# A change to a kernel

A Trainium2 kernel in raw Bass. Each change is traced through the code before it is run; then its result is given, and at the end why.

## The inputs

From the reference program:

~~~python
kernel_name = 'mk_flamingo_gated_d1_seqx_r4_95759a'
_drawn_inputs = setup_inputs
def setup_inputs(seed: int=0):
    np.random.seed(seed)
    _w = jnp.asarray
    def _rec_inputs():
        import jax
        import jax.numpy as jnp
        _rk = jax.random.key(seed)
        x = 7.22e-05 + 1 * jax.random.normal(jax.random.fold_in(_rk, 1), (16, 128, 512), jnp.float32)
        _lenS = 128 - jax.random.randint(jax.random.fold_in(_rk, 7), (16,), 0, max(1, 128 // 4) + 1, jnp.int32)
        _lenS2 = 128 - jax.random.randint(jax.random.fold_in(_rk, 8), (16,), 0, max(1, 128 // 4) + 1, jnp.int32)
        _ctx_2048P = jax.random.normal(jax.random.fold_in(_rk, 11), (16, 16, 512), jnp.float32)
        _ctx_2048c = jax.random.dirichlet(jax.random.fold_in(_rk, 511), 0.3 * jnp.ones((16,), jnp.float32), (16, 128))
        _ctx_2048t = jnp.einsum('bsk,bkd->bsd', _ctx_2048c, _ctx_2048P)
        _ctx_2048t = _ctx_2048t * jax.lax.rsqrt(jnp.mean(jnp.square(_ctx_2048t)) + 1e-12) * 0.953939
        ctx_2048 = 4.13588e-05 + 0.999923 * (_ctx_2048t + 0.3 * jax.random.normal(jax.random.fold_in(_rk, 611), (16, 128, 512), jnp.float32))
        _g = jax.random.normal(jax.random.fold_in(_rk, 9001), (2, 1), jnp.float32)
        _g = jnp.sign(_g) * jnp.maximum(jnp.abs(_g), 1.0) + (_g == 0) * 1.0
        g_xattn = _g[0]
        g_ffn = _g[1]
        return (x, ctx_2048, g_xattn, g_ffn)
    x, ctx_2048, g_xattn, g_ffn = _rec_inputs()
    def _L0_xattn_setup():
        import jax, jax.numpy as jnp
        import numpy as np
        N_HEAD = 8
        key = jax.random.key(seed)
        k1, k2, k3 = jax.random.split(key, 3)
        b, d, m = (4, 256, 512)
        c, n = (256, 512)
        q = jax.random.normal(k1, (b, d, m), dtype=jnp.float32)
        k = jax.random.normal(k2, (d // d * b, d, n), dtype=jnp.float32).reshape(b, d, n)
        v = jax.random.normal(k3, (b, c, n), dtype=jnp.float32)
        return {'q': q, 'k': k, 'v': v}
    _L0_xattn_all = _L0_xattn_setup()
    _L0_xattn_in = {k: v for k, v in _L0_xattn_all.items() if k in ()}
    del _L0_xattn_all
    def _L0_ffn_setup():
        import jax, jax.numpy as jnp
        import numpy as np
        B, S, H, E = (4, 512, 512, 8)
        key = jax.random.key(seed)
        k_x, k_wg, k_w, k_b = jax.random.split(key, 4)
        x = jax.random.normal(k_x, (B, S, H), dtype=jnp.float32)
        wg = jax.random.normal(k_wg, (H, E), dtype=jnp.float32) * (1.0 / np.sqrt(H))
        W = jax.random.normal(k_w, (E, H, H), dtype=jnp.float32) * (1.0 / np.sqrt(H))
        b = jax.random.normal(k_b, (E, H), dtype=jnp.float32) * 0.01
        return {'x': x, 'wg': wg, 'W': W, 'b': b}
    _L0_ffn_all = _L0_ffn_setup()
    _L0_ffn_in = {k: v for k, v in _L0_ffn_all.items() if k in ('wg', 'W', 'b')}
    del _L0_ffn_all
    return {'x': x, 'ctx_2048': ctx_2048, 'g_xattn': g_xattn, 'g_ffn': g_ffn, 'L0_ffn_wg': _L0_ffn_in['wg'], 'L0_ffn_W': _L0_ffn_in['W'], 'L0_ffn_b': _L0_ffn_in['b']}
def setup_inputs(seed=0):
    import zlib
    import numpy as np
    out = dict(_drawn_inputs(seed))
    spreads = {}
    factors = {'L0_ffn_b': 8.0}
    for name, (base, spread) in spreads.items():
        noise = np.random.default_rng([zlib.crc32(name.encode()), seed]).standard_normal(out[name].shape)
        drawn = base * np.exp(spread * noise) if base else spread * noise
        out[name] = jnp.asarray(drawn.astype(out[name].dtype))
    for name, factor in factors.items():
        out[name] = (out[name] * factor).astype(out[name].dtype)
    return out
~~~

## The kernel

This version passes the check below. Parts that the changes do not touch are left out, as marked.

~~~python
import concourse.bass as bass
from concourse import mybir
from contextlib import ExitStack
F32, BF16, I32, U32 = mybir.dt.float32, mybir.dt.bfloat16, mybir.dt.int32, mybir.dt.uint32
ALU = mybir.AluOpType
ACT = mybir.ActivationFunctionType
AX = mybir.AxisListType
NB, ROWS, DM = 16, 128, 512
NH, DH = 8, 16
NG, NJ = 2, 4
NC = DM // 128
STEPS = NG * NC
NP = 3
TERMS = 6
KS = TERMS * DH
KA = 128
EPS = 1e-5
NE = 8
NT = NB * ROWS
CAP = NT
TILE, ENTRY = 128, 32
NSLOT = NT // TILE + NE - 1
GROUPS = ((0, 8), (8, 12), (12, 14), (14, 16))
ROUTED = (9, 13, 15, None)
EARLY = -(-(14 * ROWS - (TILE - 1) * NE) // TILE)
PHASES = ((2, 0, EARLY), (3, EARLY, NSLOT - EARLY))
NONE = 2 * NT
REC = 2 * DM
NREC = 4
MAGIC = 1.5 * 2.0 ** 23
RING_FIRST, RING_BATCH = 33, 34
DVE_BATCH, POOL_BATCH = 2, 15
def phase_of(s):
    return next(n for n, (_, first, slots) in enumerate(PHASES) if first <= s < first + slots)
class Batch:
    def __init__(self, i, p):
        self.i, self.p = i + p // 2, p % 2
        self.b = self.i * 2 + self.p
    def known(self, b):
        return isinstance(self.b, int) and self.b == b
    def plus(self, n):
        return Batch(self.i, self.p + n) if n >= 0 else Batch(self.i - 1, self.p + n + 2)
class Chain:
    def __init__(self, eng, sem):
        self.eng, self.sem, self.base, self.n = eng, sem, 0, 0
    def add(self, op):
        op.then_inc(self.sem, 1)
        self.n += 1
    def settle(self):
        self.eng.wait_ge(self.sem, self.base + self.n)
def wait(eng, sem, value):
    if not isinstance(value, int) or value > 0:
        eng.wait_ge(sem, value)
def stand_alone(eng):
    eng.nop(nofuse=True)
class Turns:
    def __init__(self, base):
        self.base = base
        self.odd = base if isinstance(base, int) else RING_FIRST
    def at(self, n):
        return self.base + n
    def slot(self, n):
        return (self.odd + n) % 2
    def free(self, n):
        return self.base + (n - 1)
def ring_of(B):
    return Turns(B.b * RING_BATCH + RING_FIRST)
def build(nc, x_rows, x_perm, k_perm, v_t, w_t, wg_t, bias, g_attn, g_ffn, out):
    ctx = ExitStack()
    with ctx:
        def sb(name, shape, dt=F32):
            return ctx.enter_context(nc.sbuf_tensor(name, shape, dt))
        def sem(name):
            return ctx.enter_context(nc.semaphore(name))
        parts_dram = nc.dram_tensor("parts_dram", [NB, 2, NP, ROWS, DM], BF16, kind="Internal").ap()
        recs_dram = nc.dram_tensor("recs_dram", [NT, REC], F32, kind="Internal").ap()
        table_dram = nc.dram_tensor("table_dram", [NE * CAP, 2], I32, kind="Internal").ap()
# ... lines 78 to 163 left out
        ps_scores = ctx.enter_context(nc.psum_tensor("ps_scores", [128, 2, 2, DM], F32))
        ps_ring = ctx.enter_context(nc.psum_tensor("ps_ring", [128, 2, DM], F32))
        ps_pv = ctx.enter_context(nc.psum_tensor("ps_pv", [128, NG, DM], F32))
        ps_y = ps_scores[:, 0]
        ps_xt = ps_scores[:, 1]
        consts_in = sem("consts_in")
        table_set = sem("table_set")
# ... lines 171 to 199 left out
        onehot_ready, dest_ready, gate_ready = sem("onehot_ready"), sem("dest_ready"), sem("gate_ready")
# ... lines 201 to 203 left out
        tokens_in, cols_ready = sem("tokens_in"), sem("cols_ready")
        rec_in = [sem(f"rec_in{r}") for r in range(NREC)]
        f_xt_full, f_xt_ready = sem("f_xt_full"), sem("f_xt_ready")
        y_full, y_ready = sem("y_full"), sem("y_ready")
        y_stored = [sem(f"y_stored{r}") for r in range(NREC)]
        STACK_CONSTS, VALUE_CONSTS = 2, 3
        DVE_CONSTS = 20
        BIAS_CLEAR = VALUE_CONSTS + 7
        POOL_CONSTS = 14
# ... lines 213 to 215 left out
        def rounds(eng, emit, after_first=None):
            for n in range(2):
                emit(Batch(n // 2, n % 2), n > 0, False, True, True)
            start = after_first() if after_first else None
            with eng.Fori(1, 4) as i:
                for p in range(2):
                    B = Batch(i, p)
                    if start is not None:
                        start[0].base, start[0].n = (i - 1) * (2 * start[2]) + (start[1] + p * start[2]), 0
                    emit(B, True, True, True, True)
                    if start is not None:
                        assert start[0].n == start[2], (start[0].n, start[2])
            if start is not None:
                start[0].base, start[0].n = start[1] + 6 * start[2], 0
            for n in range(8, NB):
                emit(Batch(n // 2, n % 2), True, True, n + 1 < NB, n + 3 < NB)
# ... lines 232 to 245 left out
            def load_residual(B):
                wait(sp, x1_done, B.b)
                if not isinstance(B.b, int):
                    stand_alone(sp)
                sp.dma_start(x_in[:], x_rows[bass.ds(B.b, 1)].rearrange("o p m -> (o p) m")).then_inc(x_loaded, 16)
# ... lines 251 to 265 left out
            def load_weights(B):
                n = NC * NE * DM // NB
                for piece in range(2):
                    sp.dma_start(w_sb[:].rearrange("p c e n -> p (c e n)")[:, bass.ds(B.b * (2 * n) + piece * n, n)],
                                 w_t[bass.ds(B.b * 2 + piece, 1)].rearrange("o p n -> (o p) n")).then_inc(w_loaded, 16)
            def store_record(B):
                sp.wait_ge(xn2_ready, B.b + 1)
                stand_alone(sp)
                sp.dma_start(recs_dram[bass.ds(B.b * ROWS, ROWS)], rec[:, B.p]).then_inc(rec_out[B.p], 16)
# ... lines 275 to 313 left out
        def _(pool):
# ... lines 315 to 350 left out
            def rstd1(B):
                wait(pool, qn_ready, B.b)
                rstd(B, ln1_stats, mv1, rs1, ln1_rstd, float(DH))
            def rstd2(B):
                wait(pool, xn2_ready, B.b)
                rstd(B, ln2_stats, mv2, rs2, ln2_rstd, 1.0)
            def copy_values(B):
                pool.wait_ge(v_loaded, B.b * 16 + 16)
                wait(pool, pv_done, (B.b - 1) * STEPS)
                stand_alone(pool)
                chain.add(nc.gpsimd.tensor_copy(v_ones[:, B.p, :, 0, :, 0:DH], v_in[:, :, 0]))
                nc.gpsimd.tensor_copy(v_ones[:, B.p, :, 1, :, DH:2 * DH], v_in[:, :, 1]).then_inc(v_ready, 1)
            def rests(B):
                for n, (s, src) in enumerate(((1, k_in), (0, qn))):
                    pool.wait_ge(high_cast, B.b * 2 + (n + 1))
                    wait(pool, low_ready, B.b * 2)
                    nc.gpsimd.tensor_tensor(resid[:, s], src[:], parts[:, s, 0], ALU.subtract).then_inc(rest_ready, 1)
# ... lines 368 to 374 left out
            def add_attention(B):
                pool.wait_ge(high_read, B.b + 1)
                chain.add(nc.gpsimd.tensor_tensor(num[:], low_num[:], high_num[:], ALU.add))
                chain.settle()
                pool.wait_ge(recip_ready, B.b + 1)
                pool.wait_ge(x_loaded, B.b * 16 + 16)
                wait(pool, rec_out[B.p], B.i * 16)
                if not isinstance(B.b, int):
                    stand_alone(pool)
                chain.add(nc.gpsimd.tensor_tensor(num[:], num[:], den[:], ALU.mult))
                chain.settle()
                nc.gpsimd.tensor_tensor(rec[:, B.p, DM:2 * DM], num[:], x_in[:], ALU.add).then_inc(x1_done, 1)
            def split_maxima(B, g):
                if g == 1:
                    pool.wait_ge(ring_free, ring_of(B).at(1 if B.known(NB - 1) else 2))
                else:
                    pool.wait_ge(ring_free, start_turns.at(18) if B.known(0) else ring_of(B.plus(-1)).at(19))
                stand_alone(pool)
                chain.add(nc.gpsimd.tensor_copy(shift_parts[:, g, 0], shift[:, g]))
                chain.settle()
                chain.add(nc.gpsimd.tensor_tensor(shift_rest[:, g], shift[:, g], shift_parts[:, g, 0], ALU.subtract))
                chain.settle()
                if not isinstance(B.b, int):
                    stand_alone(pool)
                chain.add(nc.gpsimd.tensor_copy(shift_parts[:, g, 1], shift_rest[:, g]))
                chain.settle()
                nc.gpsimd.tensor_tensor(shift_parts[:, g, 2], shift_rest[:, g], shift_parts[:, g, 1],
                                        ALU.subtract).then_inc(shift_ready, 1)
            def load_shift(B, g):
                pool.wait_ge(shift_ready, B.b * 2 + (g + 1))
                stand_alone(pool)
                for t in range(NP):
                    pool.dma_start(q_stack[KS + t:KS + t + 1, B.p, g].rearrange("o j (c m) -> o (j c) m", c=NC),
                                 shift_parts[:, g, t]).then_inc(shift_in[g], 16)
            def store_tokens(first, last):
                for b in range(first, last):
                    pool.indirect_dma_start(table_dram, bass.IndirectOffsetOnAxis(ap=dest_i[:, b:b + 1], axis=0),
                                            entries[:, b], None).then_inc(table_out, 16)
            def spread_sums(B, g):
                pool.wait_ge(inverted, B.b * 2 + (g + 1))
                if g == 0:
                    wait(pool, recip_ready, B.b)
                stand_alone(pool)
                to = 0 if g == 0 else DH
                nc.gpsimd.tensor_copy(recip_turned[:].rearrange("p (t c) -> p t c", c=32)[:, :, to:to + DH],
                                      recip[:, g].unsqueeze(2).to_broadcast([128, DM // 32, DH])).then_inc(spread, 1)
            def read_slots(phase):
                pool.wait_ge(slots_ready, phase + 1)
                pool.wait_ge(table_out, 16 * GROUPS[PHASES[phase][0]][1])
                if phase > 0:
                    pool.wait_ge(cols_ready, phase)
                    chain.add(nc.gpsimd.iota(slot_tokens[:].rearrange("p q o -> p (q o)"), [[0, 64]], base=NONE,
                                             channel_multiplier=0))
                    chain.settle()
                pool.indirect_dma_start(slot_tokens[:].rearrange("p q o -> p (q o)"), None, table_blocks,
                                        bass.IndirectOffsetOnAxis(ap=slot_block[:, 0:1], axis=0),
                                        bounds_check=NE * CAP // ENTRY - 1, oob_is_err=False).then_inc(tokens_in, 16)
            def split_bias():
                pool.wait_ge(bias_in, 16 * 3)
                chain.add(nc.gpsimd.tensor_copy(bias_parts[:], bias_rows[:]))
                chain.settle()
                chain.add(nc.gpsimd.tensor_tensor(bias_rows[:], bias_rows[:], bias_parts[:], ALU.subtract))
                chain.settle()
                chain.add(nc.gpsimd.tensor_copy(bias_mid[:], bias_rows[:]))
                chain.settle()
                chain.add(nc.gpsimd.tensor_copy(bias_parts[32:64], bias_mid[32:64]))
                chain.settle()
                nc.gpsimd.tensor_tensor(bias_parts[64:128], bias_rows[64:128], bias_mid[64:128],
                                        ALU.subtract).then_inc(bias_split, 1)
                pool.wait_ge(bias_split, 1)
            def records_stored(batches):
                for p in range(2):
                    pool.wait_ge(rec_out[p], 16 * batches // 2)
            def gather(s):
                phase, r = phase_of(s), s % NREC
                wait(pool, y_ready, s - (NREC - 1))
                group, first, _ = PHASES[phase]
                stored, col = GROUPS[group][1] * ROWS, s - first
                pool.indirect_dma_start(recs_in[r], None, recs_dram[0:stored],
                                        bass.IndirectOffsetOnAxis(ap=token_cols[:, phase, col:col + 1], axis=0),
                                        bounds_check=stored - 1, oob_is_err=False).then_inc(rec_in[r], 16)
            def scatter(s):
                phase, r = phase_of(s), s % NREC
                col = s - PHASES[phase][1]
                pool.wait_ge(y_ready, s + 1)
                pool.indirect_dma_start(out, bass.IndirectOffsetOnAxis(ap=token_cols[:, phase, col:col + 1], axis=0),
                                        y_out[r], None,
                                        bounds_check=NT - 1, oob_is_err=False).then_inc(y_stored[r], 16)
            for n in range(3):
                B = Batch(n // 2, n % 2)
# ... lines 465 to 467 left out
                if n == 0:
                    pool.wait_ge(dve_const, VALUE_CONSTS)
                    copy_values(B)
            split_maxima(Batch(0, 0), 0)
            load_shift(Batch(0, 0), 0)
            def emit(B, prev, prev2, nxt, prep):
                if prep:
                    rstd1(B.plus(3))
                split_maxima(B, 1)
                load_shift(B, 1)
                if prev:
                    spread_sums(B.plus(-1), 1)
                    add_attention(B.plus(-1))
                if prep:
                    rests(B.plus(3))
                if prev:
                    rstd2(B.plus(-1))
                if B.known(ROUTED[0]):
                    pool.wait_ge(table_set, 16)
                    pool.wait_ge(dest_ready, 1)
                    store_tokens(0, 4)
                if B.known(ROUTED[1]):
                    pool.wait_ge(dest_ready, 2)
                    store_tokens(*GROUPS[1])
                if B.known(ROUTED[2]):
                    pool.wait_ge(dest_ready, 3)
                    store_tokens(*GROUPS[2])
                    read_slots(0)
                    records_stored(GROUPS[2][1])
                    pool.wait_ge(cols_ready, 1)
                    for s in range(NREC):
                        gather(s)
                if nxt:
                    split_maxima(B.plus(1), 0)
                    load_shift(B.plus(1), 0)
                if prep:
                    lows(B.plus(3))
                if nxt:
                    copy_values(B.plus(1))
                spread_sums(B, 0)
                if B.known(ROUTED[0]):
                    store_tokens(4, 8)
                if B.known(1):
                    split_bias()
            rounds(pool, emit, lambda: (chain, chain.n, POOL_BATCH))
            last = Batch(7, 1)
            spread_sums(last, 1)
            rstd2(last)
            for s in range(NSLOT):
                if s == 3:
                    pool.wait_ge(dest_ready, 4)
                    store_tokens(*GROUPS[3])
                    read_slots(1)
                if s + NREC == EARLY:
                    pool.wait_ge(cols_ready, 2)
                    records_stored(NB)
                scatter(s)
                if s + NREC < NSLOT:
                    gather(s + NREC)
            for r in range(NREC):
                pool.wait_ge(y_stored[r], 16 * len(range(r, NSLOT, NREC)))
        @block.scalar
        def _(act):
            act.wait_ge(consts_in, 16 * 3)
            nc.scalar.activation(gates[:, 2:4], gates[:, 0:2], ACT.Tanh).then_inc(gates_ready, 1)
            def norm1(B):
                act.wait_ge(ln1_rstd, B.b + 1)
                wait(act, rest_ready, B.b * 2)
                nc.scalar.activation(qn[:], xp_in[:], ACT.Identity, bias=rs1[:, 2:3], scale=rs1[:, 1:2]).then_inc(qn_ready, 1)
            def norm2(B):
                act.wait_ge(ln2_rstd, B.b + 1)
                nc.scalar.activation(rec[:, B.p, 0:DM], rec[:, B.p, DM:2 * DM], ACT.Identity, bias=rs2[:, 2:3],
                                     scale=rs2[:, 1:2]).then_inc(xn2_ready, 1)
            def take_rows(B):
                act.wait_ge(rows_full, B.b + 1)
                nc.scalar.copy(xt[:].rearrange("p c n -> p (c n)"), rows_bank).then_inc(rows_taken, 1)
            def cast_high(B, s):
                src, ready, value = ((qn, qn_ready, B.b + 1), (k_in, xk_in, B.b * 32 + 32))[s]
                act.wait_ge(ready, value)
                wait(act, parts_out, B.b * 16)
                nc.scalar.copy(parts[:, s, 0], src[:]).then_inc(high_cast, 1)
            def cast_mid(B):
                for n, s in enumerate((1, 0)):
                    act.wait_ge(rest_ready, B.b * 2 + (n + 1))
                    nc.scalar.copy(parts[:, s, 1], resid[:, s]).then_inc(mid_cast, 1)
            def read_low(B):
                act.wait_ge(pv_done, B.b * STEPS + NC)
                wait(act, x1_done, B.b)
                nc.scalar.mul(low_num[:], ps_pv[:, 0], low_gate[:]).then_inc(low_read, 1)
            def read_high(B):
                act.wait_ge(high_turned, B.b + 1)
                nc.scalar.mul(high_num[:], ps_pv[:, 1], high_gate[:]).then_inc(high_read, 1)
            def exp_gates(group):
                first, end = GROUPS[group]
                act.wait_ge(top_ready, group + 1)
                nc.scalar.activation(gate_exp[:, first:end], below_top[:, first:end], ACT.Exp).then_inc(gate_summed, 1)
            def evacuate(s, bank):
                act.wait_ge(f_xt_full, s + 1)
                wait(act, y_full, s - 1)
                nc.scalar.copy(f_xt[:, s % 2].rearrange("p c n -> p (c n)"), bank).then_inc(f_xt_ready, 1)
            def exps(B, k):
                for jp in range(2):
                    act.wait_ge(scores_ready, B.b * (2 * STEPS) + (2 * k + jp + 1))
                    if jp == 0:
                        wait(act, pv_done, B.b * STEPS + (k - 1))
                    nc.scalar.activation(probs[:, k % 2, 2 * jp:2 * jp + 2], ps_scores[:, jp], ACT.Exp).then_inc(exp_done, 1)
            for n in range(3):
                B = Batch(n // 2, n % 2)
# ... lines 576 to 594 left out
                            exp_gates(group)
                    if k == (5 if B.known(NB - 1) else 4) and prev:
                        norm2(B.plus(-1))
                    if k == 5:
                        read_low(B)
                    if k == 7 and prev:
                        take_rows(B.plus(-1))
            rounds(act, emit)
            read_high(Batch(7, 1))
            for s in range(NSLOT):
                if s == 3:
                    norm2(Batch(7, 1))
                    take_rows(Batch(7, 1))
                if s == 4:
                    exp_gates(3)
                evacuate(s, ps_xt[:, s % 2])
        @block.vector
        def _(dve):
            chain = Chain(dve, dve_chain)
            first_steps = [lambda: nc.vector.memset(stacks[KS:KA, 0].rearrange("p s g j m -> p (s g j m)"), 0.0),
                           lambda: nc.vector.memset(stacks[KS:KS + NP, 0, 1].rearrange("p g j m -> p (g j m)"), 1.0),
                           lambda: nc.vector.memset(v_ones[:].rearrange("p a c g j d -> p (a c g j d)"), 1.0)]
            steps = [lambda: nc.vector.memset(low_half[:], 0.0)]
            steps += [lambda j=j: nc.vector.memset(low_half[32 * j:32 * j + DH], 1.0) for j in range(NJ)]
            steps += [lambda: nc.vector.tensor_scalar(high_half[:], low_half[:], -1.0, 1.0, ALU.mult, ALU.add),
                      lambda: nc.vector.memset(bias_rows[:], 0.0),
# ... lines 621 to 628 left out
            def set_constants(steps, first):
                for n, step in enumerate(steps):
                    step().then_inc(dve_const, 1)
                    dve.wait_ge(dve_const, first + n + 1)
            def maximum(u, n, k, c):
                g, j = divmod(k, NJ)
                dve.wait_ge(ring_full, u.at(n + 1))
                nc.vector.tensor_reduce(neg_max[:, g, j, c:c + 1], ps_ring[:, u.slot(n)], AX.X, ALU.max,
                                        negate=True).then_inc(ring_free, 1)
            def take_maxima(B, u, n, g):
                dve.wait_ge(ring_full, u.at(n + 1))
                wait(dve, shift_in[g], B.b * 48)
                nc.vector.tensor_copy(shift[:, g], ps_ring[0:NJ * NC, u.slot(n), 0:128]).then_inc(ring_free, 1)
            def stats1(B):
                dve.wait_ge(xk_in, B.b * 32 + 32)
                chain.add(nc.vector.bn_stats(st1[:], xp_in[:]))
            def mean1(B):
                chain.settle()
                stand_alone(dve)
                nc.vector.bn_aggr(mv1[:], st1[:]).then_inc(ln1_stats, 1)
# ... lines 649 to 654 left out
            def invert_sums(B, g):
                dve.wait_ge((low_turned, high_turned)[g], B.b + 1)
                wait(dve, spread, B.b * 2 + (g - 1))
                at = DH if g == 0 else 0
                nc.vector.reciprocal(recip[:, g], den_turned[:, g].rearrange("p (t c) -> p t c", c=32)[:, :, at]
                                     ).then_inc(inverted, 1)
            def turn_back(B):
                dve.wait_ge(spread, B.b * 2 + 2)
                wait(dve, x1_done, B.b)
                nc.vector.transpose(den[:], recip_turned[:]).then_inc(recip_ready, 1)
            def stats2(B):
                dve.wait_ge(x1_done, B.b + 1)
                chain.add(nc.vector.bn_stats(st2[:], rec[:, B.p, DM:2 * DM]))
            def mean2(B):
                chain.settle()
                stand_alone(dve)
                nc.vector.bn_aggr(mv2[:], st2[:]).then_inc(ln2_stats, 1)
            def take_logits(B):
                dve.wait_ge(logits_full, B.b + 1)
                nc.vector.tensor_copy(logits[:, bass.ds(B.b, 1)].rearrange("p o e -> p (o e)"),
                                      rows_bank[:, 0:NE]).then_inc(logits_taken, 1)
            def wide(ap, n, e):
                return ap.unsqueeze(2).to_broadcast([128, n, e])
            def each(ap, n):
                return ap.unsqueeze(1).to_broadcast([128, n, NE])
            def find_experts(group):
                first, end = GROUPS[group]
                n, of = end - first, slice(first, end)
                dve.wait_ge(logits_taken, end)
                chain.add(nc.vector.tensor_reduce(top[:, of], logits[:, of], AX.X, ALU.max))
                chain.settle()
                chain.add(nc.vector.tensor_tensor(equal[:, of], logits[:, of], wide(top[:, of], n, NE), ALU.is_equal))
                nc.vector.tensor_tensor(below_top[:, of], logits[:, of], wide(top[:, of], n, NE),
                                        ALU.subtract).then_inc(top_ready, 1)
                chain.settle()
                chain.add(nc.vector.tensor_tensor(equal[:, of], equal[:, of], each(expert_rank[:], n), ALU.mult))
                chain.settle()
                chain.add(nc.vector.tensor_reduce(best[:, of], equal[:, of], AX.X, ALU.max))
                chain.settle()
                nc.vector.tensor_tensor(onehot[:, of], each(expert_rank[:], n), wide(best[:, of], n, NE),
                                        ALU.is_equal).then_inc(onehot_ready, 1)
            def take_ranks(group, bank):
                first, end = GROUPS[group]
                n, of = end - first, slice(first, end)
                dve.wait_ge(ranks_full, group + 1)
                chain.add(nc.vector.tensor_tensor(place[:, of], bank[:, 0:n * NE].rearrange("p (b e) -> p b e", e=NE),
                                                  each(count[:], n), ALU.add))
                chain.settle()
                chain.add(nc.vector.tensor_tensor(count[:], count[:], bank[:, n * NE:(n + 1) * NE], ALU.add))
                chain.settle()
                nc.vector.tensor_tensor(place[:, of], place[:, of], onehot[:, of], ALU.mult).then_inc(ranks_taken, 1)
                dve.wait_ge(ranks_taken, group + 1)
                chain.add(nc.vector.reduce_sum(dest_f[:, of], place[:, of], AX.X))
            def find_gates(group):
                of = slice(*GROUPS[group])
                dve.wait_ge(gate_summed, group + 1)
                chain.add(nc.vector.reduce_sum(gate_sum[:, of], gate_exp[:, of], AX.X))
                chain.settle()
                chain.add(nc.vector.reciprocal(gate_inv[:, of], gate_sum[:, of]))
                chain.settle()
                chain.add(nc.vector.tensor_scalar(entries[:, of, 1].bitcast(F32), gate_inv[:, of], gates[:, 3:4], None,
                                                  ALU.mult))
                chain.settle()
                nc.vector.tensor_copy(dest_i[:, of], dest_f[:, of]).then_inc(dest_ready, 1)
            def count_tiles(phase):
                full = -(TILE - 1) / 2 if phase == 0 else (TILE - 1) / 2
                chain.add(nc.vector.scalar_tensor_tensor(counts_n[:], expert_iota[:], -float(CAP), count[:], ALU.mult,
                                                         ALU.add))
                chain.settle()
                chain.add(nc.vector.tensor_scalar(counts_n[:], counts_n[:], full, 1.0 / TILE, ALU.add, ALU.mult))
                chain.settle()
                chain.add(nc.vector.tensor_scalar(counts_n[:], counts_n[:], MAGIC, None, ALU.add))
                chain.settle()
                chain.add(nc.vector.scalar_tensor_tensor(tiles[:], counts_n[:], MAGIC, taken[:, 0:NE], ALU.subtract,
                                                         ALU.subtract))
                chain.settle()
                chain.add(nc.vector.tensor_tensor(tri[:], up_to[:], tiles[:].unsqueeze(1).to_broadcast([128, NE, NE]),
                                                  ALU.mult))
                chain.settle()
                chain.add(nc.vector.reduce_sum(ends[:], tri[:], AX.X))
                chain.settle()
                chain.add(nc.vector.tensor_scalar(passed[:], ends[:], slot_iota[:], None, ALU.is_le))
            def find_blocks(phase):
                chain.add(nc.vector.tensor_tensor(skip[:], taken[:, 1:NE + 1], taken[:, 0:NE], ALU.subtract))
                chain.settle()
                chain.add(nc.vector.scalar_tensor_tensor(skip[:], skip[:], float(CAP // TILE), tiles[:], ALU.add,
                                                         ALU.subtract))
                chain.settle()
                chain.add(nc.vector.tensor_tensor(skip[:], skip[:], passed[:], ALU.mult))
                chain.settle()
                chain.add(nc.vector.reduce_sum(slot_f[:, 1:2], skip[:], AX.X))
                chain.settle()
                chain.add(nc.vector.scalar_tensor_tensor(slot_f[:, 1:2], slot_f[:, 1:2], taken[:, 0:1], slot_iota[:],
                                                         ALU.add, ALU.add))
                chain.settle()
                wait(dve, tokens_in, 16 * phase)
                nc.vector.scalar_tensor_tensor(slot_block[:], slot_f[:, 1:2], float(TILE // ENTRY), part[:], ALU.mult,
                                               ALU.add).then_inc(slots_ready, 1)
            def name_experts(phase):
                chain.add(nc.vector.reduce_sum(slot_f[:, 0:1], passed[:], AX.X))
                chain.settle()
                chain.add(nc.vector.tensor_scalar(expert_wide[:], slot_f[:, 0:1].to_broadcast([128, 32]), float(NE - 1),
                                                  None, ALU.min))
                chain.settle()
                chain.add(nc.vector.transpose(expert_cols[:], expert_wide[:]))
                chain.settle()
                chain.add(nc.vector.tensor_copy(slot_expert[:, phase], expert_cols[:]))
                nc.vector.tensor_scalar(choose_bias[:, phase], expert_cols[:], slot_iota[:], None,
                                        ALU.is_equal).then_inc(expert_ready, 1)
            def take_tiles(phase):
                chain.add(nc.vector.tensor_tensor(skip[:], tiles[:], ends[:], ALU.subtract))
                chain.settle()
                chain.add(nc.vector.tensor_scalar(skip[:], skip[:], float(PHASES[phase][2]), 0.0, ALU.add, ALU.max))
                chain.settle()
                chain.add(nc.vector.tensor_tensor(skip[:], skip[:], tiles[:], ALU.min))
                chain.settle()
                chain.add(nc.vector.tensor_tensor(taken[:, 0:NE], taken[:, 0:NE], skip[:], ALU.add))
                chain.settle()
            def take_columns(phase):
                dve.wait_ge(tokens_in, 16 * (phase + 1))
                chain.add(nc.vector.transpose(token_cols[:, phase], slot_tokens[:, :, 0]))
                chain.settle()
                nc.vector.transpose(gate_cols[:, phase], slot_tokens[:, :, 1].bitcast(F32)).then_inc(cols_ready, 1)
            def combine(s, bank):
                phase, r = phase_of(s), s % NREC
                col = s - PHASES[phase][1]
                dve.wait_ge(y_full, s + 1)
                wait(dve, y_stored[r], s // NREC * 16)
                nc.vector.scalar_tensor_tensor(y_out[r], bank, gate_cols[:, phase, col:col + 1],
                                               recs_in[r][:, DM:2 * DM], ALU.mult, ALU.add).then_inc(y_ready, 1)
# ... lines 785 to 807 left out
            def emit(B, prev, prev2, nxt, prep):
                u, n = ring_of(B), 0
                for k in range(STEPS):
                    for c in range(NC):
# ... lines 812 to 838 left out
                            if at == (3, 3):
                                mean2(attended)
                        if at == (6, 2):
                            turn_sums(B, 0)
                        for group in range(2):
                            if B.known(ROUTED[group]):
                                if at == (1, 1):
                                    find_experts(group)
                                if at == (4, 0):
                                    take_ranks(group, ranks_bank)
                                if at == (5, 0):
                                    find_gates(group)
                        if B.known(ROUTED[2]):
                            if at == (1, 1):
                                find_experts(2)
                            if at == (2, 0):
                                take_ranks(2, ps_ring[:, 0])
                                count_tiles(0)
                                find_blocks(0)
                            if at == (3, 0):
                                find_gates(2)
                                name_experts(0)
                                take_tiles(0)
                            if at == (6, 3):
                                take_columns(0)
                        if at == (7, 1):
                            invert_sums(B, 0)
            rounds(dve, emit, lambda: (chain, chain.n, DVE_BATCH))
            def add_attention(B):
                dve.wait_ge(high_read, B.b + 1)
                chain.add(nc.vector.tensor_tensor(num[:], low_num[:], high_num[:], ALU.add))
                chain.settle()
                dve.wait_ge(recip_ready, B.b + 1)
                dve.wait_ge(x_loaded, B.b * 16 + 16)
                dve.wait_ge(rec_out[B.p], B.i * 16)
                chain.add(nc.vector.tensor_tensor(num[:], num[:], den[:], ALU.mult))
                chain.settle()
                chain.add(nc.vector.tensor_tensor(rec[:, B.p, DM:2 * DM], num[:], x_in[:], ALU.add))
                chain.settle()
                chain.add(nc.vector.bn_stats(st2[:], rec[:, B.p, DM:2 * DM]))
            last = Batch(7, 1)
            turn_sums(last, 1)
            invert_sums(last, 1)
            turn_back(last)
            take_logits(last.plus(-1))
            add_attention(last)
            mean2(last)
            for s in range(NSLOT):
                if s == 2:
                    take_logits(last)
                    find_experts(3)
                if s == 3:
                    take_ranks(3, ps_ring[:, 1])
                    find_gates(3)
                    count_tiles(1)
                    find_blocks(1)
                if s == 4:
                    name_experts(1)
                if s == 5:
                    take_columns(1)
                combine(s, ps_y[:, s % 2])
        @block.tensor
        def _(pe):
            def scores_for_max(B, u, n, k, chunks=range(NC)):
                g, j = divmod(k, NJ)
                if j == 0 and 0 in chunks:
                    pe.wait_ge(stack_in[B.p][g], B.i * (16 * 6) + 16 * 6)
                for c in chunks:
                    wait(pe, ring_free, u.free(n + c))
                    nc.tensor.matmul(ps_ring[:, u.slot(n + c)], q_stack[0:KS, B.p, g, j, c * 128:(c + 1) * 128],
                                     k_stack[0:KS, B.p, g, j], start=True, stop=True).then_inc(ring_full, 1)
            def turn_maxima(B, u, n, g):
                pe.wait_ge(ring_free, u.free(max(n, 1)))
                nc.tensor.transpose(ps_ring[0:NJ * NC, u.slot(n), 0:128], neg_max[:, g].rearrange("p j c -> p (j c)"),
                                    identity[:]).then_inc(ring_full, 1)
            def scores(B, k, jp):
                g, c = divmod(k, NC)
                if c == 0 and jp == 0:
                    pe.wait_ge(shift_in[g], B.b * 48 + 48)
                    if B.known(0) or B.known(1):
                        pe.wait_ge(pads_in, 16)
                wait(pe, exp_done, B.b * (2 * STEPS) + (2 * k + jp - 1))
                for j in (2 * jp, 2 * jp + 1):
                    last = nc.tensor.matmul(ps_scores[:, jp, j % 2], k_stack[0:KA, B.p, g, j, c * 128:(c + 1) * 128],
                                            q_stack[0:KA, B.p, g, j], start=True, stop=True)
                last.then_inc(scores_ready, 1)
            def values(B, k):
                g, c = divmod(k, NC)
                pe.wait_ge(exp_done, B.b * (2 * STEPS) + (2 * k + 2))
                if k == 0:
                    pe.wait_ge(v_ready, B.b + 1)
                if c == 0:
                    wait(pe, (low_turned, high_read)[g], B.b)
                    if g == 0 and (not isinstance(B.b, int) or B.b > 1):
                        pe.wait_ge(logits_taken, B.b - 1)
                    if g == 1 and B.known(ROUTED[0]):
                        pe.wait_ge(ranks_taken, 1)
                    if g == 1 and B.known(ROUTED[1]):
                        pe.wait_ge(ranks_taken, 2)
                for j in range(NJ):
                    last = nc.tensor.matmul(ps_pv[32 * j:32 * j + 32, g], v_ones[:, B.p, c, g, j], probs[:, k % 2, j],
                                            start=c == 0, stop=c == NC - 1)
                last.then_inc(pv_done, 1)
            def turn_rows(B):
                pe.wait_ge(xn2_ready, B.b + 1)
                pe.wait_ge(low_turned, B.b + (1 if B.known(NB - 1) else 2))
                for c in range(NC):
                    last = nc.tensor.transpose(rows_bank[:, c * 128:(c + 1) * 128], rec[:, B.p, c * 128:(c + 1) * 128],
                                               identity[:])
                last.then_inc(rows_full, 1)
            def route(B):
                pe.wait_ge(rows_taken, B.b + 1)
                for c in range(NC):
                    last = nc.tensor.matmul(rows_bank[:, 0:NE], xt[:, c], wg_sb[:, c], start=c == 0, stop=c == NC - 1)
                last.then_inc(logits_full, 1)
            def rank(group, bank):
                first, end = GROUPS[group]
                n = end - first
                pe.wait_ge(onehot_ready, group + 1)
                for b in range(n):
                    nc.tensor.matmul(bank[:, n * NE:(n + 1) * NE], ones_bf[:], onehot[:, first + b], start=b == 0,
                                     stop=b == n - 1)
                nc.tensor.matmul(bank[:, 0:n * NE], earlier[:], onehot[:, first:end].rearrange("p b e -> p (b e)"),
                                 start=True, stop=False)
                for b in range(n - 1):
                    last = nc.tensor.matmul(bank[:, (b + 1) * NE:n * NE].rearrange("p (b e) -> p b e", e=NE), ones_bf[:],
                                            onehot[:, first + b:first + b + 1].to_broadcast([128, n - 1 - b, NE]),
                                            start=False, stop=b == n - 2)
                last.then_inc(ranks_full, 1)
            def turn_slot(s, bank):
                pe.wait_ge(rec_in[s % NREC], 16 * (s // NREC + 1))
                for c in range(NC):
                    last = nc.tensor.transpose(bank[:, c * 128:(c + 1) * 128], recs_in[s % NREC][:, c * 128:(c + 1) * 128],
                                               identity[:])
                last.then_inc(f_xt_full, 1)
            def expert(s):
                phase = phase_of(s)
                col = s - PHASES[phase][1]
                bank = ps_y[:, s % 2]
                if col == 0:
                    pe.wait_ge(expert_ready, phase + 1)
                e = nc.tensor.value_load(slot_expert[0:1, phase, col:col + 1], min_val=0, max_val=NE - 1)
                wait(pe, y_ready, s - 1)
                nc.tensor.matmul(bank, choose_bias[:, phase, col:col + 1].to_broadcast([128, 128]), bias_parts[:],
                                 start=True, stop=False)
                pe.wait_ge(f_xt_ready, s + 1)
                for c in range(NC):
                    last = nc.tensor.matmul(bank, f_xt[:, s % 2, c],
                                            w_sb[:, c, bass.ds(e, 1)].rearrange("p o n -> p (o n)"),
                                            start=False, stop=c == NC - 1)
                last.then_inc(y_full, 1)
            pe.wait_ge(pool_const, POOL_CONSTS)
            pe.wait_ge(dve_const, STACK_CONSTS)
            pe.wait_ge(consts_in, 16 * 3)
            n = 0
            for k in range(STEPS):
# ... lines 995 to 1000 left out
            def emit(B, prev, prev2, nxt, prep):
                u, n = ring_of(B), 0
                for k in range(STEPS):
# ... lines 1004 to 1021 left out
                    for group in range(2):
                        if k == 3 and B.known(ROUTED[group]):
                            pe.wait_ge(high_read, B.b)
                            rank(group, ranks_bank)
                    if k == 1 and B.known(ROUTED[2]):
# ... lines 1027 to 1031 left out
                        n += 1
                    if k == 0 and prev2:
                        route(B.plus(-2))
            pe.wait_ge(dve_const, DVE_CONSTS)
            rounds(pe, emit)
            last = Batch(7, 1)
            route(last.plus(-1))
            values(last, STEPS - 1)
            pe.wait_ge(w_loaded, 16 * NB)
            pe.wait_ge(bias_split, 1)
            turn_slot(0, ps_xt[:, 0])
            for s in range(NSLOT):
                if s == 2:
                    turn_rows(last)
                if s + 1 < NSLOT:
                    wait(pe, f_xt_ready, s)
                    turn_slot(s + 1, ps_xt[:, (s + 1) % 2])
                if s == 2:
                    route(last)
                expert(s)
                if s == 2:
                    rank(3, ps_ring[:, 1])
def kernel(x, ctx_2048, g_xattn, g_ffn, L0_ffn_wg, L0_ffn_W, L0_ffn_b):
    import numpy as np
    import concourse.bacc as bacc
    from concourse import mybir as mb
    from concourse.bass_utils import run_bass_kernel_spmd as run
    x = np.ascontiguousarray(x)
    c = np.ascontiguousarray(ctx_2048)
    def feature_first(a):
        return a.reshape(NB, NJ, NG, DH, DM).transpose(0, 3, 2, 1, 4).reshape(NB, ROWS, DM)
    arrays = {
        "x_rows": x,
        "x_perm": feature_first(x),
        "k_perm": feature_first(c),
        "v_t": c.reshape(NB, NJ, NG, DH, NC, 128).transpose(0, 5, 4, 2, 1, 3).reshape(NB, 128, DM),
        "w_t": np.asarray(L0_ffn_W).transpose(2, 0, 1).reshape(NC, 128, NE * DM).transpose(1, 0, 2)
               .reshape(128, NB, NC * NE * DM // NB).transpose(1, 0, 2),
        "wg_t": np.asarray(L0_ffn_wg).reshape(NC, 128, NE).transpose(1, 0, 2).reshape(128, NC * NE),
        "bias": np.asarray(L0_ffn_b).reshape(NE * DM),
        "g_attn": np.asarray(g_xattn).reshape(1),
        "g_ffn": np.asarray(g_ffn).reshape(1),
    }
    arrays = {name: np.ascontiguousarray(a) for name, a in arrays.items()}
    nc = bacc.Bacc("TRN2", target_bir_lowering=False, num_devices=1)
    args = {name: nc.dram_tensor(name, a.shape, mb.dt.from_np(a.dtype), kind="ExternalInput").ap()
            for name, a in arrays.items()}
    out = nc.dram_tensor("out", [NT, DM], F32, kind="ExternalOutput").ap()
    build(nc, out=out, **args)
    r = run(nc, [arrays], core_ids=[0])
    return r.results[0]["out"].reshape(NB, ROWS, DM)
~~~

## The check

Each version is built for the chip and then run in the instruction-level simulator with its race detector on. The run must end, and the outputs must be finite and agree with the reference within bounds. A version can fail by a data race, a semaphore race, a deadlock, NaN or inf, wrong values, a read of memory that it has not written, or a refusal by the build. The simulator fills memory that was never written with NaN and refuses most reads of bytes that still belong to an earlier tile. The race detector takes semaphore waits and drains, with what follows from them, as order. Queue order serves between TensorE's matmuls and transposes, except in the row-tile case below; on another engine it does not order a compute instruction's write after an earlier compute instruction's read, whatever the distance. It also counts as data races, when nothing orders them, two engines on one PSUM bank and 32-partition quadrant, reads included; two matmuls from different row tiles of one tiling mode into one bank and quadrant; and two Pool instructions in which different Q7 cores both read or both write the same 16 partitions, the cores being counted from each operand's start partition. A wait on an engine's compute instruction covers its earlier compute instructions. Most reads of SBUF or PSUM bytes last written under another tensor's name are refused, padding included.

## Change 1, to the kernel above

~~~diff
--- before.py
+++ after.py
@@ -22,8 +22,11 @@
 NSLOT = NT // TILE + NE - 1
 GROUPS = ((0, 8), (8, 12), (12, 14), (14, 16))
 ROUTED = (9, 13, 15, None)
-EARLY = -(-(14 * ROWS - (TILE - 1) * NE) // TILE)
-PHASES = ((2, 0, EARLY), (3, EARLY, NSLOT - EARLY))
+def full_tiles(batches):
+    return -(-(batches * ROWS - (TILE - 1) * NE) // TILE)
+PHASES = ((1, 0, full_tiles(12)), (2, full_tiles(12), full_tiles(14) - full_tiles(12)),
+          (3, full_tiles(14), NSLOT - full_tiles(14)))
+FIRST_LATE = PHASES[2][1]
 NONE = 2 * NT
 REC = 2 * DM
 NREC = 4
@@ -477,26 +480,18 @@
                 load_shift(B, 1)
                 if prev:
                     spread_sums(B.plus(-1), 1)
+                    if B.known(ROUTED[2]):
+                        pool.wait_ge(dest_ready, 3)
+                        store_tokens(*GROUPS[2])
                     add_attention(B.plus(-1))
                 if prep:
                     rests(B.plus(3))
                 if prev:
                     rstd2(B.plus(-1))
-                if B.known(ROUTED[0]):
-                    pool.wait_ge(table_set, 16)
-                    pool.wait_ge(dest_ready, 1)
-                    store_tokens(0, 4)
-                if B.known(ROUTED[1]):
-                    pool.wait_ge(dest_ready, 2)
-                    store_tokens(*GROUPS[1])
                 if B.known(ROUTED[2]):
-                    pool.wait_ge(dest_ready, 3)
-                    store_tokens(*GROUPS[2])
-                    read_slots(0)
-                    records_stored(GROUPS[2][1])
-                    pool.wait_ge(cols_ready, 1)
                     for s in range(NREC):
                         gather(s)
+                    read_slots(1)
                 if nxt:
                     split_maxima(B.plus(1), 0)
                     load_shift(B.plus(1), 0)
@@ -506,21 +501,39 @@
                     copy_values(B.plus(1))
                 spread_sums(B, 0)
                 if B.known(ROUTED[0]):
-                    store_tokens(4, 8)
+                    pool.wait_ge(table_set, 16)
+                    pool.wait_ge(dest_ready, 1)
+                if isinstance(B.b, int) and ROUTED[0] <= B.b < ROUTED[0] + 4:
+                    store_tokens(2 * (B.b - ROUTED[0]), 2 * (B.b - ROUTED[0]) + 2)
+                if B.known(ROUTED[1]):
+                    pool.wait_ge(dest_ready, 2)
+                    store_tokens(*GROUPS[1])
+                if B.known(ROUTED[1] + 1):
+                    read_slots(0)
+                    records_stored(GROUPS[1][1])
+                    pool.wait_ge(cols_ready, 1)
                 if B.known(1):
                     split_bias()
             rounds(pool, emit, lambda: (chain, chain.n, POOL_BATCH))
             last = Batch(7, 1)
             spread_sums(last, 1)
             rstd2(last)
-            for s in range(NSLOT):
-                if s == 3:
+            for s in range(FIRST_LATE):
+                if s + NREC == PHASES[1][1]:
+                    pool.wait_ge(cols_ready, 2)
+                    records_stored(GROUPS[2][1])
+                if s == 4:
                     pool.wait_ge(dest_ready, 4)
                     store_tokens(*GROUPS[3])
-                    read_slots(1)
-                if s + NREC == EARLY:
-                    pool.wait_ge(cols_ready, 2)
-                    records_stored(NB)
+                scatter(s)
+                if s + NREC < FIRST_LATE:
+                    gather(s + NREC)
+            read_slots(2)
+            records_stored(NB)
+            pool.wait_ge(cols_ready, 3)
+            for s in range(FIRST_LATE, FIRST_LATE + NREC):
+                gather(s)
+            for s in range(FIRST_LATE, NSLOT):
                 scatter(s)
                 if s + NREC < NSLOT:
                     gather(s + NREC)
@@ -604,8 +617,9 @@
             for s in range(NSLOT):
                 if s == 3:
                     norm2(Batch(7, 1))
+                if s == 4:
                     take_rows(Batch(7, 1))
-                if s == 4:
+                if s == 5:
                     exp_gates(3)
                 evacuate(s, ps_xt[:, s % 2])
         @block.vector
@@ -717,7 +731,7 @@
                 chain.settle()
                 nc.vector.tensor_copy(dest_i[:, of], dest_f[:, of]).then_inc(dest_ready, 1)
             def count_tiles(phase):
-                full = -(TILE - 1) / 2 if phase == 0 else (TILE - 1) / 2
+                full = -(TILE - 1) / 2 if phase < 2 else (TILE - 1) / 2
                 chain.add(nc.vector.scalar_tensor_tensor(counts_n[:], expert_iota[:], -float(CAP), count[:], ALU.mult,
                                                          ALU.add))
                 chain.settle()
@@ -848,19 +862,29 @@
                                     take_ranks(group, ranks_bank)
                                 if at == (5, 0):
                                     find_gates(group)
+                        if B.known(ROUTED[1]):
+                            if at == (5, 2):
+                                count_tiles(0)
+                            if at == (6, 0):
+                                find_blocks(0)
+                            if at == (6, 3):
+                                name_experts(0)
+                            if at == (7, 0):
+                                take_tiles(0)
                         if B.known(ROUTED[2]):
+                            if at == (0, 2):
+                                take_columns(0)
                             if at == (1, 1):
                                 find_experts(2)
                             if at == (2, 0):
                                 take_ranks(2, ps_ring[:, 0])
-                                count_tiles(0)
-                                find_blocks(0)
+                                find_gates(2)
                             if at == (3, 0):
-                                find_gates(2)
-                                name_experts(0)
-                                take_tiles(0)
-                            if at == (6, 3):
-                                take_columns(0)
+                                count_tiles(1)
+                                find_blocks(1)
+                            if at == (4, 0):
+                                name_experts(1)
+                                take_tiles(1)
                         if at == (7, 1):
                             invert_sums(B, 0)
             rounds(dve, emit, lambda: (chain, chain.n, DVE_BATCH))
@@ -883,19 +907,19 @@
             take_logits(last.plus(-1))
             add_attention(last)
             mean2(last)
+            take_columns(1)
             for s in range(NSLOT):
-                if s == 2:
+                if s == 3:
                     take_logits(last)
                     find_experts(3)
-                if s == 3:
+                if s == 4:
                     take_ranks(3, ps_ring[:, 1])
                     find_gates(3)
-                    count_tiles(1)
-                    find_blocks(1)
-                if s == 4:
-                    name_experts(1)
-                if s == 5:
-                    take_columns(1)
+                    count_tiles(2)
+                    find_blocks(2)
+                    name_experts(2)
+                if s == FIRST_LATE:
+                    take_columns(2)
                 combine(s, ps_y[:, s % 2])
         @block.tensor
         def _(pe):
@@ -1041,15 +1065,15 @@
             pe.wait_ge(bias_split, 1)
             turn_slot(0, ps_xt[:, 0])
             for s in range(NSLOT):
-                if s == 2:
-                    turn_rows(last)
                 if s + 1 < NSLOT:
                     wait(pe, f_xt_ready, s)
                     turn_slot(s + 1, ps_xt[:, (s + 1) % 2])
-                if s == 2:
+                if s == 3:
                     route(last)
                 expert(s)
                 if s == 2:
+                    turn_rows(last)
+                if s == 3:
                     rank(3, ps_ring[:, 1])
 def kernel(x, ctx_2048, g_xattn, g_ffn, L0_ffn_wg, L0_ffn_W, L0_ffn_b):
     import numpy as np
~~~

### Trace

1. The hunks, in order.
 - Constants: `EARLY` gives way to `full_tiles`. `PHASES` grows to three entries, and `FIRST_LATE` is new.
 - Pool `emit`: the token stores of groups 0 and 1 move behind `spread_sums(B, 0)`. Group 2's store moves ahead of `add_attention`. `read_slots(0)` goes to batch 14, while four gathers and `read_slots(1)` sit in batch 15.
 - Pool tail: one loop to `FIRST_LATE`, then `read_slots(2)` and four gathers, then a second loop.
 - ACT tail: `take_rows` at s=4, `exp_gates(3)` at s=5.
 - `count_tiles`: floor for phases 0 and 1.
 - DVE `emit`: phase 0 planning in batch 13, `take_columns(0)` at (0, 2) of batch 15, phase 1 planning in batch 15.
 - DVE tail: `take_columns(1)` before the loop, group 3 work at s=3 and s=4, `take_columns(2)` at s=7.
 - PE tail: `turn_rows(last)` after `expert(2)`, `route(last)` and `rank(3)` at s=3.

2. Constants by hand. NSLOT = 16 + 8 - 1 = 23. `full_tiles(12)` = ceil((1536 - 1016)/128) = ceil(4.06) = 5. `full_tiles(14)` = ceil(776/128) = 7. So PHASES = ((1,0,5), (2,5,2), (3,7,16)) and FIRST_LATE = 7. The allocations of `token_cols`, `gate_cols`, `slot_expert` and `choose_bias` are left out; whether they follow `len(PHASES)` is not visible.

3. Token stores. Is every batch stored once and counted right? Batches 9, 10, 11 and 12 store (0,2), (2,4), (4,6), (6,8). Batch 13 stores (8,12), batch 15 stores (12,14), and the tail stores (14,16). Before `read_slots(0)` in batch 14 there are 12 stores, and the wait is 16 * 12 = 192: consistent. `table_set` and `dest_ready` 1 are still waited on ahead of the first store. The store of (12,14) follows `pool.wait_ge(cols_ready, 1)`, which implies `tokens_in` 16, so the table read of phase 0 has landed.

4. Batch 14 to 15 on Pool. Pool stops at `cols_ready` 1 until DVE reaches (0, 2) of batch 15. `take_columns(0)` needs only `tokens_in` 16, already issued. The other DVE work before (0, 2) lies in left-out lines. If `turn_back` of batch 14 stood there, it would need a later Pool instruction; this cannot be judged. `records_stored(12)` waits for 96 on each `rec_out`. Record 12 cannot add to that early, since `add_attention(12)` itself waits for `rec_out[0]` at 6 * 16 = 96.

5. Batch 15 on Pool. The `dest_ready` 3 wait precedes `add_attention(14)`. DVE signals it at (2, 0), after `take_ranks(2)` and the exponentials. The printed `mean2(attended)` is at (3, 3), later than that. The position of `stats2` is left out. Then come gathers 0 to 3, and `read_slots(1)` waits for `slots_ready` 2 from DVE (3, 0), which needs only `tokens_in` 16. This part can move forward on the printed lines.

6. Planning buffers on DVE. Can `count_tiles(1)` overwrite values still being read? The last reader of `tiles` is in `take_tiles(0)`, and it is settled. `slot_block` is rewritten after `wait(dve, tokens_in, 16 * phase)`, which closes the read by the Pool queue's indirect DMA. `expert_cols` is rewritten only after later settled chain steps, which cover the earlier `choose_bias` instruction.

7. Group 3 in the tail, traced across engines.
 - ACT runs evacuate(0) to evacuate(2), `norm2`, evacuate(3), then `take_rows`.
 - PE does expert(2), then `turn_rows`, which waits for `xn2_ready` 16 from that `norm2`.
 - PE at s=3 does turn_slot(4), then `route(last)`, which waits for `rows_taken` 16. ACT gives that after evacuate(3), whose inputs (`f_xt_full` 4, `y_full` 2) are already there.
 - DVE at s=3 takes the logits, and `onehot_ready` 4 follows. PE ranks after expert(3). DVE at s=4 waits for `gate_summed` 4, which ACT gives after evacuate(4); that one needs `f_xt_full` 5 and `y_full` 3, both present.

 No cycle arises here.

8. The gather feed. Each slot needs its gather before `turn_slot`, through `pe.wait_ge(rec_in[s % NREC], 16 * (s // NREC + 1))`. In the first Pool loop, s=0, 1, 2 issue gathers 4, 5 and 6, since `s + NREC < FIRST_LATE` means s < 3. For s=3 to 6 only `scatter(s)` runs, plus the stores at s=4. At s=1 `cols_ready` 2 comes from `take_columns(1)`, ahead of the DVE loop: fine.

9. The border between slots 6 and 7. Who issues gather 7, and after what? Pool leaves the first loop only past `scatter(6)`, whose line is `pool.wait_ge(y_ready, s + 1)`, that is `y_ready` >= 7. Only then do `read_slots(2)`, `pool.wait_ge(cols_ready, 3)` and `gather(7)` follow.
 - `y_ready` reaches 7 by `combine(6)` on DVE, which starts with `dve.wait_ge(y_full, s + 1)`, that is `y_full` >= 7.
 - The seventh `y_full` increment is on the last matmul of `expert(6)`.
 - PE at s=6 runs `turn_slot(s + 1, ps_xt[:, (s + 1) % 2])` first and `expert(s)` afterwards. `turn_slot(7)` waits for `rec_in[3]` >= 16 * (7 // 4 + 1) = 32.
 - `rec_in[3]` stands at 16 from gather(3); the next increment belongs to gather(7).

10. Could anything break that ring? `rec_in[3]` is incremented only by gathers with s % 4 = 3, so 3, 7, 11 and so on. Gather 6 goes to `rec_in[2]`. PE issues its instructions in program order, and a semaphore wait ahead of `turn_slot(7)` holds `expert(6)` back as well. In the old loop gather(7) followed `scatter(3)`, four slots ahead, which is why the look-ahead of one slot on PE was harmless. Now PE waits for Pool, Pool for DVE, DVE for PE. The ring does not depend on timing.

11. DVE adds a second tie of the same kind: `take_columns(2)` at s=7 comes after `combine(6)`, and Pool needs `cols_ready` 3 before gather(7). Even without the scatter wait, DVE would stay at `combine(6)` while PE stays at `turn_slot(7)`.

12. Weighing. Orders over the table, slot and rank buffers close on the printed waits. The left-out allocations and DVE positions leave possible other faults, none of them shown. The cycle at slots 6 and 7 is certain on every schedule: `rec_in[3]` stays at 16 while PE wants 32. The forecast is that the run stalls in the tail after six combined slots, with PE, DVE and Pool waiting on each other for ever.

Verdict before the run: it deadlocks (chance of passing: 3 in 100).

### Result

The version deadlocked.

~~~text
DeadlockException: Deadlock detected!
simulate(): machine quiescent with 13 timeline(s) still parked — deadlock:
  Core 0: PE waits for PL, PL waits for DVE, DVE waits for PE.
  The program has branches, so an instruction said to be still to come may never run.
  Core 0: PE is stuck at I-7406 (Matmult, kernel.py:995): rec_in3 (Sem167) is 16 and must be >= 32. PL I-1901 (DMACopy, kernel.py:456) would add 16, but comes 9 instructions after I-1885, where PL is stuck; 3 more instructions would add to it.
  Core 0: PL is stuck at I-1885 (RegisterMove, just before kernel.py:463): y_ready (Sem171) is 6 and must be >= 7. DVE I-4674 (TensorScalarPtr, kernel.py:797) would add 1, but comes 1 instruction after I-4673, where DVE is stuck; 16 more instructions would add to it.
  Core 0: DVE is stuck at I-4673 (EventSemaphore, just before kernel.py:797): y_full (Sem170) is 6 and must be >= 7. PE I-7449 (Matmult, kernel.py:1010) would add 1, but comes 15 instructions after I-7406, where PE is stuck; 16 more instructions would add to it.
  Core 0: ACT is stuck at I-2956 (EventSemaphore, just before kernel.py:580): f_xt_full (Sem168) is 7 and must be >= 8. PE I-7409 (Matmult, kernel.py:9
~~~

## Trying a fix

Step 9 found it: PE at `rec_in3` 16 of 32 is `turn_slot(7)`, Pool at `y_ready` 6 of 7 is `scatter(6)`, DVE at `y_full` 6 of 7 is `combine(6)`. `expert(6)` must precede `turn_slot(7)`; reordering PE there also frees step 11's tie and keeps the late plan.

~~~diff
--- before.py
+++ after.py
@@ -1066,5 +1066,5 @@
             turn_slot(0, ps_xt[:, 0])
             for s in range(NSLOT):
-                if s + 1 < NSLOT:
+                if s + 1 < NSLOT and s + 1 != FIRST_LATE:
                     wait(pe, f_xt_ready, s)
                     turn_slot(s + 1, ps_xt[:, (s + 1) % 2])
@@ -1072,4 +1072,6 @@
                     route(last)
                 expert(s)
+                if s + 1 == FIRST_LATE:
+                    turn_slot(s + 1, ps_xt[:, (s + 1) % 2])
                 if s == 2:
                     turn_rows(last)
~~~

`expert(6)` needs only slot 6, already turned, so `y_full` 7 releases `combine(6)`, `scatter(6)`, `read_slots(2)`, `take_columns(2)` and `gather(7)`. `expert(6)` has waited for `f_xt_ready` 7, which covers the evacuation of slot 5 from the bank of slot 7. Every slot is still turned once, and slot 8 follows with its gather issued. The risk is a race or wrong value that the stall hid, in phase 2 or on left-out lines; the printed orders make that the smaller chance. Chance of passing: 87 in 100.

The patched version passed the check.

The run confirms that the stall is gone and the check passes; the patched version was not run on a chip. The patch cures the fault, adding no wait, and gives up the look-ahead at one slot: `turn_slot(7)` no longer comes before `expert(6)`, so ACT cannot evacuate slot 7 while PE works on `expert(6)`. "must precede" holds while Pool keeps gather(7) behind `scatter(6)` or DVE keeps `take_columns(2)` behind `combine(6)`. The other place for a fix is there, and both orders would have to change: `read_slots(2)` and gather(7) ahead of `scatter(6)`, and `take_columns(2)` ahead of `combine(6)`. "needs only slot 6" omits `y_ready` 5, already given.

## Why change 1 failed

A wait that an engine reaches before its work on item s may not depend on that work. The rule comes from the code's program order and semaphore counts. In the kernel before the change, gather(7) followed `scatter(3)` and the wait for `cols_ready` 2. DVE gave that in `take_columns(1)`, between `combine(4)` and `combine(5)`. Neither needed `expert(6)`, so the look-ahead of one slot was harmless. A chip would hang too, since the Trainium skill lists an unsatisfiable set of semaphore waits as a cause of hangs.

The trace in hindsight. The forecast was right, and steps 9 and 10 decided it. ACT is stuck too, as a follower outside the ring. Step 10's reason why the old look-ahead was harmless is incomplete: gather(7) also waited for `take_columns(1)`, which came after `combine(4)`, so the margin was smaller than the four slots it names. Steps 4 and 5 left the DVE positions in batches 14 and 15 open, and step 2 the allocations; the patched version, which differs only in the PE tail, settles those for the check. Step 11's second tie through `take_columns(2)` is in the patched version too, where it closes because `combine(6)` can finish.

To carry over. When a change delays the supply of one loop item until an earlier item is consumed, check every engine that looks ahead: an in-order wait for item s + 1 placed before the work of item s closes a cycle if the supply of item s + 1 depends on that work.
